# A change to a kernel

A Trainium2 kernel in raw Bass. Each change is traced through the code before it is run; then its result is given, and at the end why.

## The inputs

From the reference program:

~~~python
kernel_name = 'mk_perceiver_d1_seqx_r8_b17c1d'
~~~

The reference program's inputs, by name, type and shape:

~~~text
x: float32 [2, 128, 128]
ctx_1024: float32 [2, 2048, 128]
L0_xattn_Wq: float32 [128, 128]
L0_xattn_bq: float32 [128]
L0_xattn_Wk: float32 [128, 128]
L0_xattn_bk: float32 [128]
L0_xattn_Wv: float32 [128, 128]
L0_xattn_bv: float32 [128]
L0_xattn_Wo: float32 [128, 128]
L0_xattn_bo: float32 [128]
L0_attn_qkv_w: float32 [384, 128]
L0_attn_proj_w: float32 [128, 128]
L0_attn_proj_b: float32 [128]
L0_attn_slopes: float32 [16]
L0_ffn_keys: float32 [16, 128]
L0_ffn_w1: float32 [16, 512, 128]
L0_ffn_b1: float32 [16, 512]
L0_ffn_w2: float32 [16, 128, 512]
L0_ffn_b2: float32 [16, 128]
L0_ffn_rw: float32 [16, 128]
L0_ffn_rb: float32 [16]
~~~

## The kernel

This version passes the check below. Parts that the changes do not touch are left out, as marked.

~~~python
import math
import numpy as np
import concourse.bass as bass
from concourse import mybir
from contextlib import ExitStack
B, S, D, H = 2, 128, 128, 16
DK = D // H
CTX = 2048
E, F, TOP = 16, 512, 4
FC = F // 128
NK = CTX // 128
PAIRS = H // 2
GH = 4
NG = H // GH
HALF = 64
M_ROWS = 3
TERM0 = 16
TERMS = [(0, 0), (0, 1), (0, 2), (1, 0), (1, 1), (2, 0)]
K_RUNS = [(0, 3), (3, 2), (5, 1)]
SCALE = DK ** -0.5
LN_EPS = 1e-5
CLIP = 1e-12
MAX_BIAS = 8.0
ONES2 = 0x3F803F80
def build(nc, x, ctxT, wq, wk, wv, wo, bqk, bv, bo, qkvw, projw, projb, slopes,
          keysT, w1, b1, w2, b2, rwT, rb, ident_in, blocks_in, rot_in, dist_in, tri_in, quart_in, sumrow_in, sel3_in, out):
    fp32, bf16, i32 = mybir.dt.float32, mybir.dt.bfloat16, mybir.dt.int32
    ALU, ACT, AX = mybir.AluOpType, mybir.ActivationFunctionType, mybir.AxisListType
    with ExitStack() as es:
        def sb(name, shape, dt=fp32):
            return es.enter_context(nc.sbuf_tensor(name, shape, dt))
        def sem(name):
            return es.enter_context(nc.semaphore(name))
# ... lines 34 to 37 left out
        rot = sb("rot", [128, 2, DK])
        dist = sb("dist", [128, 128])
        tri = sb("tri", [128, E, E])
        quart = sb("quart", [128, GH])
        sumrow = sb("sumrow", [128, GH])
        xs = sb("xs", [128, B, D])
        cT = sb("cT", [128, B, CTX])
        wqs, wks, wvs, wos = (sb(n, [128, 128]) for n in ("wqs", "wks", "wvs", "wos"))
        qkvs = sb("qkvs", [128, 3 * D])
        projs = sb("projs", [128, D])
        cols = sb("cols", [128, 2])
        bvB, boB, pbB, slB = (sb(n, [128, w]) for n, w in (("bvB", D), ("boB", D), ("pbB", D), ("slB", H)))
        w1s = sb("w1s", [128, E * F])
        b1s = sb("b1s", [128, E * FC])
        b2s = sb("b2s", [E, D])
        keys_s, rw_s = sb("keys_s", [128, E]), sb("rw_s", [128, E])
        rb_s = sb("rb_s", [1, E])
        kst = sb("kst", [128, B, PAIRS, CTX], bf16)
        kf = sb("kf", [128, CTX])
        kr = sb("kr", [128, 2, 1024])
        kmx = sb("kmx", [128, B * H])
        vau = sb("vau", [128, B * NK, H, DK + 1])
        qst = sb("qst", [128, PAIRS, 2, B * S], bf16)
        qf = sb("qf", [128, B * S])
        qr = sb("qr", [128, B * S])
        qp = sb("qp", [128, len(TERMS), B * S], bf16)
        NE = 4
        ex = sb("ex", [128, NE, 512])
        mx2 = sb("mx2", [128, B, H, 2])
        mx = sb("mx", [128, B, H])
        ngm = sb("ngm", [128, GH])
        ngr = sb("ngr", [128, GH])
        mpad = sb("mpad", [128, 2, GH // 2, 128], bf16)
        oS = sb("oS", [128, B, 512])
# ... lines 72 to 74 left out
        mv = sb("mv", [128, B, 2])
        rstd = sb("rstd", [128, B])
        xn = sb("xn", [128, B, D])
        xT = sb("xT", [128, B * S])
        rec = sb("rec", [128, B, H])
        cn = sb("cn", [128, B, D])
# ... lines 81 to 115 left out
        parts_d = nc.dram_tensor("parts_d", [2 * B, 2, 3, DK * PAIRS, 1024], bf16).ap()
        qparts_d = nc.dram_tensor("qparts_d", [2, len(TERMS), DK * PAIRS, B * S], bf16).ap()
        kflat = kst[:].rearrange("p b r k -> p (b r k)").bitcast(fp32)
        w2s = kflat[:, 0:E * FC * D].rearrange("p (n d) -> p n d", d=D)
        sc = [kflat[:, 10240 + 2048 * i:12288 + 2048 * i].rearrange("p (h k) -> p h k", h=H) for i in range(B)]
        pT = [cT[:, b, :].rearrange("p (h k) -> p h k", h=H) for b in range(B)]
        cflat = cT[:].rearrange("p b k -> p (b k)")
        rope = [kflat[:, 8192 + 512 * n:8704 + 512 * n].rearrange("p (b n) -> p b n", b=B) for n in range(3)]
        rankw = [kflat[:, 10240 + 512 * n:10752 + 512 * n].rearrange("p (b e f) -> p b e f", b=B, e=E) for n in range(2)]
        kq = ex[:, 0:B, :].rearrange("p b (h k) -> p b h k", h=GH)
        xsq = qsq
        yT = kflat[:, 12288:12544]
        fe, fC = kr[:, 0, 0:512], kr[:, 0, 512:1024]
        kp = w1s[:, 0:6144].bitcast(bf16).rearrange("p (n t k) -> p n t k", n=2 * B, t=3)
        ksq = ex[:].rearrange("p n k -> p (n k)").bitcast(bf16).rearrange("p (n k) -> p n k", n=2 * NG)
        kfs = [kf[:], w1s[:, 6144:8192]]
        alibi = kf[:].rearrange("p (h k) -> p h k", h=H)
        hid = [cflat[:, 1024 * i:1024 * (i + 1)].rearrange("p (f t) -> p f t", f=FC) for i in range(4)]
        ps = es.enter_context(nc.psum_tensor("ps", [128, 8, 512], fp32))
        d_x, d_w, d_wq, d_wv, d_q, d_wt, d_w2, d_out, d_const, d_bl, d_bv = (sem("d_" + n) for n in (
            "x", "w", "wq", "wv", "q", "wt", "w2", "out", "const", "bl", "bv"))
        d_c = [sem(f"d_c{n}") for n in range(2 * B)]
        d_kb = [sem(f"d_kb{n}") for n in range(2 * B)]
        d_kd = [sem(f"d_kd{n}") for n in range(2 * B)]
        d_qd = sem("d_qd")
        d_fg, d_fc, d_fs = sem("d_fg"), sem("d_fc"), sem("d_fs")
        s = {n: sem("s_" + n) for n in (
            "dve", "pool", "act", "pe", "init", "rstd", "xn", "xT", "xTc", "q", "qf", "qparts", "kproj", "kfe", "kcast", "kr", "kparts",
            "ksq", "kn", "kmx", "v", "vau", "unitA", "redA", "mpad", "mT", "mrow", "scB", "exp", "pv",
            "blk", "kmxT", "ones", "v2", "zb", "va", "selb", "wp3", "w3c", "xe", "nrm", "redn", "lowa", "okc", "tab", "alibi", "qkv", "rope", "qkT", "qkTc", "s2", "sc2", "ex2", "pT", "pTd", "pTa",
            "pv2", "cn2", "gprep", "lgt", "lgs", "rex", "wts", "wTp", "wTc", "up", "gelu", "wb", "mul", "down", "y", "yc", "yt",
            "f_C", "f_Cc", "f_sc", "f_ex", "f_max", "f_pv", "f_add", "f_end", "f_clr",
            "oS", "oT", "bnd", "low", "cnt", "flag", "cn", "cnT", "cnTc", "o", "x1")}
        block = es.enter_context(nc.Block())
        def units():
            return [(8 * g + GH * f + j, g // NG, GH * (g % NG) + j, f)
                    for g in range(B * NG) for f in range(2) for j in range(GH)]
        UNITS = units()
        def turn_bank(g):
            return 7 if g <= NG else 6
        N_CONST = 17
        LEAD = 2
        LAG = 2
# ... lines 159 to 161 left out
        def bad_rows(eng):
            eng.wait_ge(s["flag"], 1)
            return eng.value_load(flag[0:1, 0:1], min_val=0, max_val=128)
# ... lines 165 to 183 left out
        def _(sp):
            sp.dma_start(wks[:], wk).then_inc(d_w, 16)
            sp.dma_start(cT[:, 0, 0:1024], ctxT[0, :, 0:1024]).then_inc(d_c[0], 16)
            sp.dma_start(xs[:], x.rearrange("b s d -> s b d")).then_inc(d_x, 16)
            sp.dma_start(cols[:, 0:2], bqk).then_inc(d_w, 16)
            sp.dma_start(ident[:], ident_in).then_inc(d_x, 16)
            sp.dma_start(wqs[:], wq).then_inc(d_wq, 16)
            sp.dma_start(cT[:, 0, 1024:CTX], ctxT[0, :, 1024:CTX]).then_inc(d_c[1], 16)
            sp.dma_start(cT[:, 1, 0:1024], ctxT[1, :, 0:1024]).then_inc(d_c[2], 16)
            sp.dma_start(wvs[:], wv).then_inc(d_wv, 16)
            sp.dma_start(cT[:, 1, 1024:CTX], ctxT[1, :, 1024:CTX]).then_inc(d_c[3], 16)
            def parts_out(n):
                sp.wait_ge(s["kparts"], n + 1)
                for a in range(2):
                    sp.dma_start(parts_d[n, a].rearrange("t r n -> r t n"), kp[HALF * a:HALF * a + HALF, n]).then_inc(d_kd[n], 16)
            def stack(n):
                b, k0 = n // 2, 1024 * (n % 2)
                sp.wait_ge(s["ones"], n + 1)
                sp.wait_ge(d_kd[n], 32)
                for a in range(2):
                    for t0, m in K_RUNS:
                        r0 = HALF * a + TERM0 + DK * t0
                        sp.dma_start(kst[r0:r0 + DK * m, b, :, k0:k0 + 1024],
                                     parts_d[n, a, 0:m].rearrange("t (d p) n -> (t d) p n", d=DK)).then_inc(d_kb[n], 16)
            sp.wait_ge(s["qparts"], 1)
            for a in range(2):
                sp.dma_start(qparts_d[a].rearrange("t r n -> r t n"), qp[HALF * a:HALF * a + HALF]).then_inc(d_qd, 16)
            parts_out(0)
            sp.wait_ge(s["init"], 1)
            sp.wait_ge(d_qd, 32)
            for a in range(2):
                r0 = HALF * a + TERM0
                sp.dma_start(qst[r0:HALF * a + HALF, :, a, :],
                             qparts_d[a].rearrange("t (d p) n -> (t d) p n", d=DK)).then_inc(d_q, 16)
            for n in range(2 * B):
                if n + 1 < 2 * B:
                    parts_out(n + 1)
                stack(n)
            for n in range(2 * B):
                sp.wait_ge(d_kd[n], 32)
            for n in range(4):
                sp.dma_start(w1s[:, n * E * F // 4:(n + 1) * E * F // 4], w1[:, n * E * F // 4:(n + 1) * E * F // 4])\
                    .then_inc(d_wt, 16)
            clip_moves(sp)
# ... lines 228 to 234 left out
        def _(pool):
            chain = [0]
            def link(ins):
                chain[0] += 1
                ins.then_inc(s["pool"], 1)
                pool.wait_ge(s["pool"], chain[0])
            def rstds(n):
                pool.wait_ge(s["rstd"], 2 * n + 1)
                pool.tensor_tensor(rstd[:], rstd[:], expo[:, 0:B], ALU.pow).then_inc(s["rstd"], 1)
            pool.dma_start(blocks[:], blocks_in).then_inc(d_bl, 16)
            pool.dma_start(bvB[:], bv.broadcast_to([128, D])).then_inc(d_bv, 16)
            def ones(n):
                pool.memset(kst[:, n // 2, :, 1024 * (n % 2):1024 * (n % 2) + 1024].bitcast(i32), ONES2).then_inc(s["ones"], 1)
# ... lines 248 to 255 left out
            link(pool.memset(vau[:, :, :, DK:DK + 1], 1.0))
            pool.sem_inc(s["init"], 1)
            for n in range(B * NK // 4):
                if n == 0:
                    pool.wait_ge(d_bv, 16)
                pool.wait_ge(s["va"], n + 1)
                v4 = vau[:, 4 * n:4 * n + 4, :, 0:DK]
                pool.tensor_tensor(v4, v4, bvB[:].rearrange("p (h d) -> p h d", h=H).unsqueeze(1).broadcast_to([128, 4, H, DK]),
                                   ALU.add).then_inc(s["vau"], 1)
            pool.wait_ge(s["nrm"], 1)
            n32 = nrm[:].rearrange("p b h -> p (b h)")
            pool.tensor_tensor(n32, n32, expo[:, 32:64], ALU.pow).then_inc(s["nrm"], 1)
            for dst, src in ((wos[:], wo), (boB[:], bo.broadcast_to([128, D])), (qkvs[:], qkvw), (projs[:], projw),
                             (pbB[:], projb.broadcast_to([128, D])), (slB[:], slopes.broadcast_to([128, H])),
                             (rot[:], rot_in), (dist[:], dist_in), (tri[:], tri_in), (quart[:], quart_in), (sumrow[:], sumrow_in),
                             (b1s[:], b1), (b2s[:], b2), (keys_s[:], keysT), (rw_s[:], rwT), (rb_s[:], rb), (sel3[:], sel3_in)):
                pool.dma_start(dst, src).then_inc(d_const, 16)
            pool.wait_ge(d_const, 16 * N_CONST)
            link(pool.tensor_scalar(sl8[:], slB[:], MAX_BIAS, None, ALU.mult))
            pool.wait_ge(s["kparts"], 2 * B)
            link(pool.tensor_tensor(alibi, dist[:].unsqueeze(1).broadcast_to([128, H, 128]),
                                    sl8[:].unsqueeze(2).broadcast_to([128, H, 128]), ALU.mult))
            link(pool.memset(neg[:], -1.0))
            link(pool.tensor_scalar(gk[:], keys_s[:], 2.0, None, ALU.mult))
            link(pool.tensor_tensor(gk[:], gk[:], rw_s[:], ALU.add))
            link(pool.tensor_tensor(ksq2[:], keys_s[:], keys_s[:], ALU.mult))
            pool.sem_inc(s["tab"], 1)
            rstds(1)
            rstds(2)
        @block.vector
        def _(dve):
            chain = [0]
            def link(ins):
                chain[0] += 1
                ins.then_inc(s["dve"], 1)
                dve.wait_ge(s["dve"], chain[0])
            def layer_norm(n):
                for b in range(B):
                    last = dve.bn_stats(st[:, b, :], xs[:, b, :])
                link(last)
                for b in range(B):
                    last = dve.bn_aggr(mv[:, b, :], st[:, b, :])
                link(last)
                dve.tensor_scalar(rstd[:], mv[:, :, 1], LN_EPS, None, ALU.add).then_inc(s["rstd"], 1)
                dve.wait_ge(s["rstd"], 2 * n + 2)
                for b in range(B):
                    last = dve.tensor_scalar(xn[:, b, :], xs[:, b, :], mv[:, b, 0:1], rstd[:, b:b + 1],
                                             ALU.subtract, ALU.mult)
                last.then_inc(s["xn"], 1)
                dve.wait_ge(s["xT"], n + 1)
                dve.tensor_copy(xT[:], ps[:, 7, 0:B * S]).then_inc(s["xTc"], 1)
            dve.memset(qst[:].bitcast(i32), 0).then_inc(s["init"], 1)
            dve.wait_ge(d_x, 32)
            link(dve.tensor_copy(identb[:], ident[:]))
            layer_norm(0)
            dve.wait_ge(d_w, 16 * 2)
            dve.wait_ge(s["q"], 1)
            link(dve.tensor_scalar(qf[:], ps[:, 7, 0:B * S], cols[:, 0:1], None, ALU.add))
            link(dve.tensor_copy(qp[:, 0:3, :], qf[:].unsqueeze(1).broadcast_to([128, 3, B * S])))
            link(dve.tensor_tensor(qr[:], qf[:], qp[:, 0, :], ALU.subtract))
            link(dve.tensor_copy(qp[:, 3:5, :], qr[:].unsqueeze(1).broadcast_to([128, 2, B * S])))
            dve.tensor_tensor(qp[:, 5, :], qr[:], qp[:, 3, :], ALU.subtract).then_inc(s["qparts"], 1)
            dve.wait_ge(d_bl, 16)
            dve.tensor_copy(blocksb[:], blocks[:]).then_inc(s["blk"], 1)
            for n in range(2 * B):
                kn = kfs[n // 2][:, 1024 * (n % 2):1024 * (n % 2) + 1024]
                if n >= 2:
                    dve.wait_ge(s["kparts"], n - 1)
                dve.wait_ge(s["kfe"], 2 * (n + 1))
                link(dve.tensor_tensor(kr[:, n % 2], kn, kp[:, n, 0, :], ALU.subtract))
                link(dve.tensor_copy(kp[:, n, 1, :], kr[:, n % 2]))
                dve.tensor_tensor(kp[:, n, 2, :], kr[:, n % 2], kp[:, n, 1, :], ALU.subtract).then_inc(s["kparts"], 1)
            def norms_max():
                dve.wait_ge(s["kn"], 1)
                dve.tensor_reduce(out=kmx[:].rearrange("p (b h) -> p b h", b=B), in_=ps[:, 6, :].rearrange("p (b c h) -> p b h c", b=B, h=H),
                                  axis=AX.X, op=ALU.max).then_inc(s["kmx"], 1)
                dve.wait_ge(s["kmx"], 1)
                dve.memset(ps[:, 6, :], 0.0).then_inc(s["zb"], 1)
                dve.tensor_tensor(qsq[:], qf[:], qf[:], ALU.mult)
                dve.tensor_scalar(blbk[:], blocks[:], cols[:, 1:2], None, ALU.mult)
            def norms_over_all():
                dve.wait_ge(s["kmxT"], 1)
                link(dve.tensor_reduce(out=kmaxc[:], in_=ps[0:B * H, 7, 0:128], axis=AX.X, op=ALU.max))
                dve.tensor_scalar(kbc[:], kmaxc[:].broadcast_to([B * H, 128]), 1.02, None, ALU.mult).then_inc(s["bnd"], 1)
            def bound_terms():
                dve.wait_ge(s["bnd"], 2)
                bnd = [ps[:, 7, 256 + B * H * t:256 + B * H * (t + 1)].rearrange("p (b h) -> p b h", b=B) for t in range(3)]
                link(dve.tensor_copy(sumq[:], bnd[0]))
                link(dve.tensor_copy(qbk[:], bnd[2]))
                dve.tensor_tensor(nrm[:], sumq[:], bnd[1], ALU.mult).then_inc(s["nrm"], 1)
                dve.wait_ge(s["nrm"], 1)
                dve.memset(ps[:, 7, :], 0.0).then_inc(s["zb"], 1)
            def maxima(n):
# ... lines 349 to 353 left out
                if u % 8 == 7:
                    g = u // 8
                    hs = slice(GH * (g % NG), GH * (g % NG) + GH)
                    dve.wait_ge(s["redA"], u + 1)
                    link(dve.tensor_tensor(mx[:, b, hs], mx2[:, b, hs, 0], mx2[:, b, hs, 1], ALU.max))
                    link(dve.tensor_scalar(ngm[:], mx[:, b, hs], -1.0, None, ALU.mult))
                    if g == 0:
                        dve.wait_ge(s["init"], 2)
                    m = mpad[:, g % 2].rearrange("p r (a c) -> p (r a) c", a=2)
                    link(dve.tensor_copy(m[:, :, 0], ngm[:]))
                    link(dve.tensor_tensor(ngr[:], ngm[:], m[:, :, 0], ALU.subtract))
                    link(dve.tensor_copy(m[:, :, 1], ngr[:]))
                    dve.tensor_tensor(m[:, :, 2], ngr[:], m[:, :, 1], ALU.subtract).then_inc(s["mpad"], 1)
            def rows(g):
                b, r = g // NG, 2 * (g % NG)
                dve.wait_ge(s["mT"], g + 1)
                for a in range(2):
                    last = dve.tensor_copy(
                        qst[HALF * a:HALF * a + M_ROWS, r:r + 2, a, b * S:(b + 1) * S],
                        ps[HALF * a:HALF * a + M_ROWS, turn_bank(g), 0:128].bitcast(bf16).rearrange("p (r n) -> p r n", r=2))
                last.then_inc(s["mrow"], 1)
            def normalise(b, bank, before):
                dve.wait_ge(s["oT"], before + b + 1)
                o = ps[:, bank, :].rearrange("p (n g c) -> p n g c", n=NG, g=GH)
                r4 = rec[:, b, :].rearrange("p (n g) -> p n g", n=NG)
                link(dve.reciprocal(r4, o[:, :, :, DK]))
                dve.tensor_tensor(cn[:, b, :].rearrange("p (n g d) -> p n g d", n=NG, g=GH), o[:, :, :, 0:DK],
                                  r4.unsqueeze(3).broadcast_to([128, NG, GH, DK]), ALU.mult).then_inc(s["cn"], 1)
            def sums(b):
                dve.wait_ge(s["pv"], NK * NG * (b + 1))
                dve.tensor_copy(oS[:, b, :], ps[:, 6 + b, :]).then_inc(s["oS"], 1)
# ... lines 385 to 398 left out
            dve.wait_ge(s["nrm"], 2)
            link(dve.tensor_tensor(low[:], qbk[:], nrm[:], ALU.subtract))
            link(dve.tensor_tensor(low[:], low[:], mx[:], ALU.subtract))
            dve.sem_inc(s["lowa"], 1)
            for b in range(B):
# ... lines 404 to 410 left out
            dve.wait_ge(s["cnt"], 2)
            dve.tensor_scalar(flag[:], ps[0:1, 7, 0:1], -1.0, 128.0, ALU.mult, ALU.add).then_inc(s["flag"], 1)
            with dve.If(bad_rows(dve)):
                dve.memset(facc[:], 0.0).then_inc(s["f_clr"], 1)
                with dve.Fori(0, B) as b:
                    with dve.Fori(0, NG) as n:
                        g = b * NG + n
                        dve.wait_ge(s["f_C"], g + 1)
                        dve.tensor_scalar(fC, ps[:, 2, :], CLIP, None, ALU.mult).then_inc(s["f_Cc"], 1)
                        with dve.Fori(0, NK) as c:
                            it = g * NK + c
# ... lines 422 to 426 left out
                            for j in range(GH):
                                q = slice(32 * j, 32 * j + DK + 1)
                                last = dve.tensor_tensor(facc[q, :], facc[q, :], ps[q, 1, 0:128], ALU.add)
                            last.then_inc(s["f_add"], 1)
                            dve.wait_ge(s["f_add"], it + 1)
# ... lines 432 to 439 left out
            dve.wait_ge(d_const, 16 * N_CONST)
            link(dve.tensor_tensor(xs[:], xs[:], boB[:].unsqueeze(1).broadcast_to([128, B, D]), ALU.add))
            link(dve.tensor_tensor(xs[:], xs[:], ps[:, 6, 0:B * D].rearrange("p (b d) -> p b d", b=B), ALU.add))
            layer_norm(1)
            for b in range(B):
# ... lines 445 to 449 left out
                for a in range(2):
                    dve.tensor_tensor(t[:, :, a], qk[:, :, a], cs[:, a].unsqueeze(1).broadcast_to(h2), ALU.mult)
                    last = dve.tensor_tensor(u[:, :, a], qk[:, :, 1 - a], sn[:, a].unsqueeze(1).broadcast_to(h2), ALU.mult)
                link(last)
                dve.tensor_tensor(rope[2][:, b, :], rope[0][:, b, :], rope[1][:, b, :], ALU.add).then_inc(s["rope"], 1)
            for b in range(B):
                dve.wait_ge(s["qkT"], b + 1)
                dve.tensor_copy(qT[:, b, :], ps[:, 6 + b, 0:128])
                dve.tensor_tensor(kq[:, b], ps[:, 6 + b, 128:256].unsqueeze(1).broadcast_to([128, GH, 128]),
                                  quart[:].unsqueeze(2).broadcast_to([128, GH, 128]), ALU.mult).then_inc(s["qkTc"], 1)
            dve.wait_ge(s["tab"], 1)
            def weights_back(u):
                dve.wait_ge(s["pT"], u + 1)
                dve.tensor_copy(pT[u // NG][:, 4 * (u % NG):4 * (u % NG) + 4, :],
                                ps[:, u, :].rearrange("p (h k) -> p h k", h=4)).then_inc(s["pTd"], 1)
            for u in range(B * NG):
                b, hs = u // NG, slice(GH * (u % NG), GH * (u % NG) + GH)
                dve.wait_ge(s["s2"], u + 1)
                link(dve.scalar_tensor_tensor(out=sc[b][:, hs, :].rearrange("p h k -> p (h k)"), in0=ps[:, u, :], scalar=SCALE,
                                              in1=alibi[:, hs, :].rearrange("p h k -> p (h k)"), op0=ALU.mult, op1=ALU.add))
                link(dve.tensor_reduce(out=sm[:, b, hs], in_=sc[b][:, hs, :], axis=AX.X, op=ALU.max))
                dve.tensor_scalar(sm[:, b, hs], sm[:, b, hs], -1.0, None, ALU.mult).then_inc(s["sc2"], 1)
                if u >= 2 and u % 2 == 0:
                    weights_back(u - 2)
# ... lines 474 to 480 left out
            dve.tensor_copy(cnT[:], ps[:, 3, 0:B * S]).then_inc(s["cnTc"], 1)
            link(dve.tensor_tensor(xs[:], xs[:], pbB[:].unsqueeze(1).broadcast_to([128, B, D]), ALU.add))
            dve.wait_ge(s["o"], 2)
            link(dve.tensor_tensor(xs[:], xs[:], ps[:, 2, 0:B * D].rearrange("p (b d) -> p b d", b=B), ALU.add))
            layer_norm(2)
            dve.wait_ge(s["xTc"], 3)
            dve.tensor_tensor(xsq[:], xT[:], xT[:], ALU.mult).then_inc(s["lgs"], 1)
            dve.wait_ge(s["lgt"], 1)
            link(dve.tensor_copy(lg[:], ps[:, 7, 256:256 + B * E].rearrange("p (b e) -> p b e", b=B)))
            link(dve.tensor_reduce(out=lmx[:], in_=lg[:], axis=AX.X, op=ALU.max))
            dve.tensor_tensor(wr[:], lg[:], lmx[:].unsqueeze(2).broadcast_to([128, B, E]), ALU.subtract).then_inc(s["rex"], 1)
            gt, eq = rankw
            for b in range(B):
                f_ = lg[:, b].unsqueeze(1).broadcast_to([128, E, E])
                e_ = lg[:, b].unsqueeze(2).broadcast_to([128, E, E])
                dve.tensor_tensor(gt[:, b], f_, e_, ALU.is_gt)
                last = dve.tensor_tensor(eq[:, b], f_, e_, ALU.is_equal)
# ... lines 498 to 501 left out
            link(dve.tensor_tensor(gt.rearrange("p b e f -> p (b e f)"), gt.rearrange("p b e f -> p (b e f)"),
                                   eq.rearrange("p b e f -> p (b e f)"), ALU.add))
            link(dve.tensor_reduce(out=rk[:], in_=gt, axis=AX.X, op=ALU.add))
            dve.wait_ge(s["rex"], 2)
            link(dve.scalar_tensor_tensor(out=wr[:], in0=rk[:], scalar=TOP - 0.5, in1=wr[:], op0=ALU.is_lt, op1=ALU.mult))
            link(dve.tensor_reduce(out=wsum[:], in_=wr[:], axis=AX.X, op=ALU.add))
            link(dve.reciprocal(wsum[:], wsum[:]))
            link(dve.tensor_tensor(wr[:], wr[:], wsum[:].unsqueeze(2).broadcast_to([128, B, E]), ALU.mult))
            link(dve.tensor_copy(wr3[:, :, 0, :], wr[:]))
            link(dve.tensor_tensor(wrr[:], wr[:], wr3[:, :, 0, :], ALU.subtract))
            link(dve.tensor_copy(wr3[:, :, 1, :], wrr[:]))
            dve.tensor_tensor(wr3[:, :, 2, :], wrr[:], wr3[:, :, 1, :], ALU.subtract).then_inc(s["wts"], 1)
            dve.wait_ge(s["wTp"], 1)
            dve.tensor_copy(w3T[:], ps[0:3 * E, 5, 0:B * S // 2].bitcast(bf16)).then_inc(s["wTc"], 1)
            dve.wait_ge(s["wTp"], 2)
            dve.tensor_copy(wT[:], ps[0:E, 7, 0:B * S]).then_inc(s["wTc"], 1)
            for e in range(E):
                dve.wait_ge(s["gelu"], FC * (e + 1))
                dve.wait_ge(s["wb"], e + 1)
                dve.tensor_tensor(hid[e % 4], hid[e % 4],
                                  ps[:, 4 + e % 2, 0:B * S].unsqueeze(1).broadcast_to([128, FC, B * S]), ALU.mult)\
                    .then_inc(s["mul"], 1)
            dve.wait_ge(s["y"], 1)
            dve.tensor_copy(yT, ps[:, 6, 0:B * S]).then_inc(s["yc"], 1)
            dve.wait_ge(s["yt"], 1)
            dve.tensor_tensor(xs[:], xs[:], ps[:, 7, 0:B * D].rearrange("p (b d) -> p b d", b=B), ALU.add).then_inc(s["x1"], 1)
        @block.scalar
        def _(act):
            act.wait_ge(s["pool"], 1)
            act.activation(zero[:, 0:B], expo[:, 0:B], ACT.Exp)
            act.wait_ge(d_w, 16 * 2)
            def k_piece(u):
                n = u // 2
                h = slice(512 * (u % 2), 512 * (u % 2) + 512)
                act.wait_ge(s["kproj"], u + 1)
                act.activation(kp[:, n, 0, h], ps[:, u % 4, :], ACT.Identity, bias=cols[:, 1:2])
                act.activation(kfs[n // 2][:, 512 * (u % 4):512 * (u % 4) + 512], ps[:, u % 4, :], ACT.Identity,
                               bias=cols[:, 1:2]).then_inc(s["kfe"], 1)
                act.activation(ksq[:, u, :], ps[:, u % 4, :], ACT.Square).then_inc(s["ksq"], 1)
            def v_piece(n):
                act.wait_ge(s["v"], n + 1)
                act.activation(vau[:, 4 * n:4 * n + 4, :, 0:DK], ps[:, 4 + n % 2, :].rearrange("p (c h d) -> p c h d", c=4, h=H),
                               ACT.Copy).then_inc(s["va"], 1)
            for n in range(B * NG + 4):
                if n < B * NG:
                    k_piece(n)
                if n >= 4:
                    v_piece(n - 4)
            for g in range(B * NG):
                for c in range(NK):
                    n = NK * g + c
                    act.wait_ge(s["scB"], n + 1)
                    if n >= NE:
                        act.wait_ge(s["pv"], n - NE + 1)
                    act.activation(ex[:, n % NE, :], ps[:, 4 + n % 2, :], ACT.Exp, scale=SCALE).then_inc(s["exp"], 1)
            act.wait_ge(s["lowa"], 1)
            act.activation(nrm[:], low[:], ACT.Exp, scale=SCALE).then_inc(s["okc"], 1)
            with act.If(bad_rows(act)):
                with act.Fori(0, B * NG * NK) as it:
                    act.wait_ge(s["f_sc"], it + 1)
                    act.activation(fe, ps[:, 0, :], ACT.Exp, scale=SCALE).then_inc(s["f_ex"], 1)
            act.wait_ge(d_const, 16 * N_CONST)
            act.activation(sel3b[:], sel3[:], ACT.Copy).then_inc(s["selb"], 1)
# ... lines 565 to 569 left out
            def weights_back(u):
                act.wait_ge(s["pT"], u + 1)
                act.activation(pT[u // NG][:, 4 * (u % NG):4 * (u % NG) + 4, :], ps[:, u, :].rearrange("p (h k) -> p h k", h=4),
                               ACT.Copy).then_inc(s["pTa"], 1)
            for u in range(B * NG):
                b = u // NG
                act.wait_ge(s["sc2"], u + 1)
                for h in range(GH * (u % NG), GH * (u % NG) + GH):
                    last = act.activation(sc[b][:, h, :], sc[b][:, h, :], ACT.Exp, bias=sm[:, b, h:h + 1])
                last.then_inc(s["ex2"], 1)
                if u >= 2 and u % 2 == 0:
# ... lines 581 to 584 left out
            for e in range(E):
                if e >= 4:
                    act.wait_ge(s["down"], e - 3)
                for n in range(FC):
                    act.wait_ge(s["up"], 2 * e + n // 2 + 1)
                    act.activation(hid[e % 4][:, n, :], ps[:, (2 * e + n // 2) % 4, 256 * (n % 2):256 * (n % 2) + 256], ACT.Gelu,
                                   bias=b1s[:, FC * e + n:FC * e + n + 1]).then_inc(s["gelu"], 1)
        @block.tensor
        def _(pe):
            cTf = cT[:].rearrange("p b k -> p (b k)")
            def norms(u):
                pe.wait_ge(s["ksq"], u + 1)
                if u == 0:
                    pe.wait_ge(s["blk"], 1)
                for c in range(4):
                    c0 = H * (4 * u + c)
                    last = pe.matmul(ps[:, 6, c0:c0 + H], ksq[:, u, 128 * c:128 * c + 128], blocksb[:], start=True, stop=True)
                if u == B * NG - 1:
                    last.then_inc(s["kn"], 1)
            def norms_turned():
                pe.wait_ge(s["kmx"], 1)
                pe.transpose(ps[0:B * H, 7, 0:128], kmx[:], ident[:]).then_inc(s["kmxT"], 1)
            def bound():
                pe.wait_ge(s["bnd"], 1)
                pe.matmul(ps[:, 7, 256 + B * H:256 + 2 * B * H], kbc[:], ident[0:B * H, 0:B * H], start=True, stop=True)
                for b in range(B):
                    c0 = 256 + H * b
                    pe.matmul(ps[:, 7, c0:c0 + H], qsq[:, b * S:(b + 1) * S], blocks[:], start=True, stop=True)
                    c0 += 2 * B * H
                    last = pe.matmul(ps[:, 7, c0:c0 + H], qf[:, b * S:(b + 1) * S], blbk[:], start=True, stop=True)
                last.then_inc(s["bnd"], 1)
            def keys(u):
                pe.wait_ge(d_c[u // 2], 16)
                if u >= 4:
                    pe.wait_ge(s["ksq"], u - 3)
                pe.matmul(ps[:, u % 4, :], wks[:], cTf[:, 512 * u:512 * u + 512], start=True, stop=True)\
                    .then_inc(s["kproj"], 1)
            def vals(n):
                if n >= 2:
                    pe.wait_ge(s["va"], n - 1)
                pe.wait_ge(d_wv, 16)
                for j in range(4):
                    c = 4 * n + j
                    last = pe.matmul(ps[:, 4 + n % 2, 128 * j:128 * j + 128], cTf[:, 128 * c:128 * c + 128], wvs[:],
                                     start=True, stop=True)
                last.then_inc(s["v"], 1)
            pe.wait_ge(d_w, 16 * 2)
            keys(0)
            keys(1)
            pe.wait_ge(s["xn"], 1)
            for b in range(B):
                last = pe.transpose(ps[:, 7, b * S:(b + 1) * S], xn[:, b, :], ident[:])
            last.then_inc(s["xT"], 1)
            keys(2)
            pe.wait_ge(s["xTc"], 1)
            pe.wait_ge(d_wq, 16)
            pe.matmul(ps[:, 7, 0:B * S], wqs[:], xT[:], start=True, stop=True).then_inc(s["q"], 1)
            keys(3)
            for n in range(4):
                vals(n)
                keys(4 + n)
            def unit(n):
                u, b, h, f = UNITS[n]
                if u == 0:
                    pe.wait_ge(d_q, 32)
                    pe.wait_ge(s["ksq"], NG * B)
                if u % 32 in (0, GH):
                    pe.wait_ge(d_kb[2 * b + f], 32 * len(K_RUNS))
                if u >= 2:
                    pe.wait_ge(s["redA"], u - 1)
                for j in range(2):
                    k0 = 1024 * f + 512 * j
                    last = pe.matmul(ps[:, 2 * (u % 2) + j, :], qst[:, h // 2, h % 2, b * S:(b + 1) * S],
                                     kst[:, b, h // 2, k0:k0 + 512], start=True, stop=True)
                last.then_inc(s["unitA"], 1)
            def turn(g):
                pe.wait_ge(s["mpad"], g + 1)
                if g:
                    pe.wait_ge(s["mrow"], g)
                else:
                    pe.wait_ge(s["zb"], 2)
                if g == NG + 1:
                    pe.wait_ge(s["oS"], 1)
                for r in range(2):
                    last = pe.transpose(ps[:, turn_bank(g), 64 * r:64 * r + 64].bitcast(bf16), mpad[:, g % 2, r, :], identb[:])
                last.then_inc(s["mT"], 1)
# ... lines 671 to 697 left out
            def ahead(n):
                if n < len(UNITS):
                    unit(n)
                if n % 8 == 0 and n:
                    turn(n // 8 - 1)
            for nu in range(8 + LEAD):
# ... lines 704 to 711 left out
                if 3 <= nu < 3 + NG:
                    vals(NG + nu - 3)
            nu = 8 + LEAD
            for g in range(B * NG):
# ... lines 716 to 724 left out
            def turn_sums(b):
                for n in range(NG):
                    last = pe.transpose(ps[:, 4 + b, 128 * n:128 * n + 128], oS[:, b, 128 * n:128 * n + 128], ident[:])
                return last
# ... lines 729 to 734 left out
            with pe.If(bad_rows(pe)):
                pe.wait_ge(d_const, 16 * N_CONST)
                pe.sem_inc(s["f_pv"], 1)
                with pe.Fori(0, B * NG) as g:
                    pe.wait_ge(d_fg, (g + 1) * 48)
                    for j in range(GH):
                        last = pe.matmul(ps[:, 2, 128 * j:128 * j + 128], sumrow[:, j:j + 1].broadcast_to([128, 128]), fo[:],
                                         start=True, stop=True)
                    last.then_inc(s["f_C"], 1)
# ... lines 744 to 767 left out
            def turn_norm(n):
                pe.wait_ge(s["xn"], n + 1)
                for b in range(B):
                    last = pe.transpose(ps[:, 7, b * S:(b + 1) * S], xn[:, b, :], ident[:])
                last.then_inc(s["xT"], 1)
                pe.wait_ge(s["xTc"], n + 1)
            turn_norm(1)
            for b in range(B):
                pe.matmul(ps[:, 4 + b, 0:3 * D], xT[:, b * S:(b + 1) * S], qkvs[:], start=True, stop=True).then_inc(s["qkv"], 1)
            for b in range(B):
                pe.wait_ge(s["rope"], b + 1)
# ... lines 779 to 781 left out
            for b in range(B):
                pe.wait_ge(s["qkTc"], B if b else 1)
                for n in range(NG):
                    r = slice(32 * n, 32 * n + 32)
                    if b == 1 and n == 0:
                        pe.wait_ge(s["v2"], B)
# ... lines 788 to 802 left out
            def turn_sums2(b):
                pe.wait_ge(s["oS"], B + b + 1)
                for n in range(NG):
                    last = pe.transpose(ps[:, 4 * b + 1, 128 * n:128 * n + 128], oS[:, b, 128 * n:128 * n + 128], ident[:])
                last.then_inc(s["oT"], 1)
# ... lines 808 to 829 left out
            def up(e):
                if e >= 2:
                    pe.wait_ge(s["gelu"], FC * (e - 1))
                pe.wait_ge(d_wt, 16 * 4)
                for n in range(FC):
                    f0 = F * e + 128 * n
                    last = pe.matmul(ps[:, (2 * e + n // 2) % 4, 256 * (n % 2):256 * (n % 2) + 256], w1s[:, f0:f0 + 128], xT[:],
                                     start=True, stop=True)
                    if n % 2:
                        last.then_inc(s["up"], 1)
            def weights(e):
                if e >= 2:
                    pe.wait_ge(s["mul"], e - 1)
                if e == 1:
                    pe.wait_ge(s["wTc"], 2)
                pe.matmul(ps[:, 4 + e % 2, 0:B * S], sel3b[:, e:e + 1].broadcast_to([3 * E, 128]), w3T[:], start=True, stop=True)\
                    .then_inc(s["wb"], 1)
            def down(e):
                pe.wait_ge(s["mul"], e + 1)
                for n in range(FC):
                    last = pe.matmul(ps[:, 6, 0:B * S], w2s[:, FC * e + n, :], hid[e % 4][:, n, :],
                                     start=(e == 0 and n == 0), stop=False)
                last.then_inc(s["down"], 1)
            up(0)
            pe.wait_ge(s["lgs"], 1)
            for b in range(B):
                o = ps[:, 7, 256 + E * b:256 + E * (b + 1)]
                pe.matmul(o, xsq[:, b * S:(b + 1) * S], neg[:, 0:E], start=True, stop=False)
                pe.matmul(o, neg[:], ksq2[:], start=False, stop=False)
                pe.matmul(o, xT[:, b * S:(b + 1) * S], gk[:], start=False, stop=False)
                last = pe.matmul(o, onec[0:1, :], rb_s[:], start=False, stop=True)
            last.then_inc(s["lgt"], 1)
# ... lines 862 to 884 left out
ROWS = np.arange(D).reshape(PAIRS, 2, DK).transpose(1, 2, 0).reshape(D)
def shape_tables():
    ident = np.eye(128, dtype=np.float32)
    blocks = np.eye(H, dtype=np.float32)[ROWS // DK]
    inv = (np.float32(1.0) / np.float32(10000.0) ** (np.arange(0, DK, 2, dtype=np.float32) / np.float32(DK)))
    freqs = np.arange(S, dtype=np.float32)[:, None] * inv[None, :].astype(np.float32)
    sin, cos = np.sin(freqs), np.cos(freqs)
    rot = np.stack([np.concatenate([cos, cos], 1), np.concatenate([-sin, sin], 1)], 1).astype(np.float32)
    pos = np.arange(S, dtype=np.float32)
    dist = np.minimum(pos[None, :] - pos[:, None], 0).astype(np.float32)
    tri = np.broadcast_to(np.tril(np.ones((E, E), np.float32), -1)[None], (128, E, E)).copy()
    quart = np.tile(np.repeat(np.eye(GH, dtype=np.float32), DK, axis=0), (NG, 1))
    sumrow = np.zeros((128, GH), np.float32)
    sumrow[32 * np.arange(GH) + DK, np.arange(GH)] = 1
    return {"ident": ident, "blocks": blocks, "rot": rot, "dist": dist, "tri": tri, "quart": quart, "sumrow": sumrow, "sel3": np.tile(np.eye(E, dtype=np.float32), (3, 1)),}
def kernel(**inputs):
# ... lines 901 to 906 left out
    arrays = {
        "x": i["x"],
        "ctxT": i["ctx_1024"].transpose(0, 2, 1),
        "wq": i[p + "Wq"][ROWS].T, "wk": i[p + "Wk"][ROWS].T, "wv": i[p + "Wv"].T, "wo": i[p + "Wo"].T,
        "bqk": _np.stack([i[p + "bq"][ROWS], i[p + "bk"][ROWS]], axis=1), "bv": i[p + "bv"][None], "bo": i[p + "bo"][None],
        "qkvw": i["L0_attn_qkv_w"].T, "projw": i["L0_attn_proj_w"].T, "projb": i["L0_attn_proj_b"][None],
        "slopes": i["L0_attn_slopes"][None],
# ... lines 914 to 922 left out
    for name, a in arrays.items():
        feed["in_" + name] = _np.ascontiguousarray(a)
        args.append(nc.dram_tensor("in_" + name, a.shape, _mybir.dt.from_np(a.dtype), kind="ExternalInput").ap())
    args.append(nc.dram_tensor("out_x", (B, S, D), _mybir.dt.float32, kind="ExternalOutput").ap())
# ... lines 927 to 929 left out
~~~

## The check

Each version is built for the chip and then run in the instruction-level simulator with its race detector on. The run must end, and the outputs must be finite and agree with the reference within bounds. A version can fail by a data race, a semaphore race, a deadlock, NaN or inf, wrong values, a read of memory that it has not written, or a refusal by the build. The simulator fills memory that was never written with NaN and refuses most reads of bytes that still belong to an earlier tile. The race detector takes semaphore waits and drains, with what follows from them, as order. Queue order serves between TensorE's matmuls and transposes, except in the row-tile case below; on another engine it does not order a compute instruction's write after an earlier compute instruction's read, whatever the distance. It also counts as data races, when nothing orders them, two engines on one PSUM bank and 32-partition quadrant, reads included; two matmuls from different row tiles of one tiling mode into one bank and quadrant; and two Pool instructions in which different Q7 cores both read or both write the same 16 partitions, the cores being counted from each operand's start partition. A wait on an engine's compute instruction covers its earlier compute instructions. Most reads of SBUF or PSUM bytes last written under another tensor's name are refused, padding included.

## Change 1, to the kernel above

~~~diff
--- before.py
+++ after.py
@@ -53,7 +53,7 @@
         keys_s, rw_s = sb("keys_s", [128, E]), sb("rw_s", [128, E])
         rb_s = sb("rb_s", [1, E])
         kst = sb("kst", [128, B, PAIRS, CTX], bf16)
-        kf = sb("kf", [128, CTX])
+        alibi = sb("alibi", [128, H, 128])
         kr = sb("kr", [128, 2, 1024])
         kmx = sb("kmx", [128, B * H])
         vau = sb("vau", [128, B * NK, H, DK + 1])
@@ -128,8 +128,6 @@
         fe, fC = kr[:, 0, 0:512], kr[:, 0, 512:1024]
         kp = w1s[:, 0:6144].bitcast(bf16).rearrange("p (n t k) -> p n t k", n=2 * B, t=3)
         ksq = ex[:].rearrange("p n k -> p (n k)").bitcast(bf16).rearrange("p (n k) -> p n k", n=2 * NG)
-        kfs = [kf[:], w1s[:, 6144:8192]]
-        alibi = kf[:].rearrange("p (h k) -> p h k", h=H)
         hid = [cflat[:, 1024 * i:1024 * (i + 1)].rearrange("p (f t) -> p f t", f=FC) for i in range(4)]
         ps = es.enter_context(nc.psum_tensor("ps", [128, 8, 512], fp32))
         d_x, d_w, d_wq, d_wv, d_q, d_wt, d_w2, d_out, d_const, d_bl, d_bv = (sem("d_" + n) for n in (
@@ -140,7 +138,7 @@
         d_qd = sem("d_qd")
         d_fg, d_fc, d_fs = sem("d_fg"), sem("d_fc"), sem("d_fs")
         s = {n: sem("s_" + n) for n in (
-            "dve", "pool", "act", "pe", "init", "rstd", "xn", "xT", "xTc", "q", "qf", "qparts", "kproj", "kfe", "kcast", "kr", "kparts",
+            "dve", "pool", "act", "pe", "init", "rstd", "xn", "xT", "xTc", "q", "qf", "qparts", "kproj", "k0", "kcast", "kr", "kparts",
             "ksq", "kn", "kmx", "v", "vau", "unitA", "redA", "mpad", "mT", "mrow", "scB", "exp", "pv",
             "blk", "kmxT", "ones", "v2", "zb", "va", "selb", "wp3", "w3c", "xe", "nrm", "redn", "lowa", "okc", "tab", "alibi", "qkv", "rope", "qkT", "qkTc", "s2", "sc2", "ex2", "pT", "pTd", "pTa",
             "pv2", "cn2", "gprep", "lgt", "lgs", "rex", "wts", "wTp", "wTc", "up", "gelu", "wb", "mul", "down", "y", "yc", "yt",
@@ -205,10 +203,10 @@
                         r0 = HALF * a + TERM0 + DK * t0
                         sp.dma_start(kst[r0:r0 + DK * m, b, :, k0:k0 + 1024],
                                      parts_d[n, a, 0:m].rearrange("t (d p) n -> (t d) p n", d=DK)).then_inc(d_kb[n], 16)
+            parts_out(0)
             sp.wait_ge(s["qparts"], 1)
             for a in range(2):
                 sp.dma_start(qparts_d[a].rearrange("t r n -> r t n"), qp[HALF * a:HALF * a + HALF]).then_inc(d_qd, 16)
-            parts_out(0)
             sp.wait_ge(s["init"], 1)
             sp.wait_ge(d_qd, 32)
             for a in range(2):
@@ -272,8 +270,7 @@
                 pool.dma_start(dst, src).then_inc(d_const, 16)
             pool.wait_ge(d_const, 16 * N_CONST)
             link(pool.tensor_scalar(sl8[:], slB[:], MAX_BIAS, None, ALU.mult))
-            pool.wait_ge(s["kparts"], 2 * B)
-            link(pool.tensor_tensor(alibi, dist[:].unsqueeze(1).broadcast_to([128, H, 128]),
+            link(pool.tensor_tensor(alibi[:], dist[:].unsqueeze(1).broadcast_to([128, H, 128]),
                                     sl8[:].unsqueeze(2).broadcast_to([128, H, 128]), ALU.mult))
             link(pool.memset(neg[:], -1.0))
             link(pool.tensor_scalar(gk[:], keys_s[:], 2.0, None, ALU.mult))
@@ -308,23 +305,28 @@
             dve.wait_ge(d_x, 32)
             link(dve.tensor_copy(identb[:], ident[:]))
             layer_norm(0)
-            dve.wait_ge(d_w, 16 * 2)
-            dve.wait_ge(s["q"], 1)
-            link(dve.tensor_scalar(qf[:], ps[:, 7, 0:B * S], cols[:, 0:1], None, ALU.add))
-            link(dve.tensor_copy(qp[:, 0:3, :], qf[:].unsqueeze(1).broadcast_to([128, 3, B * S])))
+            def k_parts(n):
+                k3 = [kp[:, n, t, :] for t in range(3)]
+                rest = kr[:, n % 2]
+                dve.wait_ge(s["k0"], 2 * (n + 1))
+                if n == 0:
+                    dve.wait_ge(d_w, 16 * 2)
+                if n >= 2:
+                    dve.wait_ge(s["kparts"], n - 1)
+                dve.scalar_tensor_tensor(out=rest, in0=ps[:, 2 * (n % 2):2 * (n % 2) + 2, :].rearrange("p a k -> p (a k)"),
+                                         scalar=cols[:, 1:2], in1=k3[0], op0=ALU.add, op1=ALU.subtract).then_inc(s["kr"], 1)
+                dve.wait_ge(s["kr"], n + 1)
+                link(dve.tensor_copy(k3[1], rest))
+                dve.tensor_tensor(k3[2], rest, k3[1], ALU.subtract).then_inc(s["kparts"], 1)
+            k_parts(0)
+            dve.wait_ge(s["qf"], 2)
             link(dve.tensor_tensor(qr[:], qf[:], qp[:, 0, :], ALU.subtract))
             link(dve.tensor_copy(qp[:, 3:5, :], qr[:].unsqueeze(1).broadcast_to([128, 2, B * S])))
             dve.tensor_tensor(qp[:, 5, :], qr[:], qp[:, 3, :], ALU.subtract).then_inc(s["qparts"], 1)
             dve.wait_ge(d_bl, 16)
             dve.tensor_copy(blocksb[:], blocks[:]).then_inc(s["blk"], 1)
-            for n in range(2 * B):
-                kn = kfs[n // 2][:, 1024 * (n % 2):1024 * (n % 2) + 1024]
-                if n >= 2:
-                    dve.wait_ge(s["kparts"], n - 1)
-                dve.wait_ge(s["kfe"], 2 * (n + 1))
-                link(dve.tensor_tensor(kr[:, n % 2], kn, kp[:, n, 0, :], ALU.subtract))
-                link(dve.tensor_copy(kp[:, n, 1, :], kr[:, n % 2]))
-                dve.tensor_tensor(kp[:, n, 2, :], kr[:, n % 2], kp[:, n, 1, :], ALU.subtract).then_inc(s["kparts"], 1)
+            for n in range(1, 2 * B):
+                k_parts(n)
             def norms_max():
                 dve.wait_ge(s["kn"], 1)
                 dve.tensor_reduce(out=kmx[:].rearrange("p (b h) -> p b h", b=B), in_=ps[:, 6, :].rearrange("p (b c h) -> p b h c", b=B, h=H),
@@ -530,23 +532,37 @@
             act.wait_ge(s["pool"], 1)
             act.activation(zero[:, 0:B], expo[:, 0:B], ACT.Exp)
             act.wait_ge(d_w, 16 * 2)
-            def k_piece(u):
-                n = u // 2
-                h = slice(512 * (u % 2), 512 * (u % 2) + 512)
+            def k_first(u):
                 act.wait_ge(s["kproj"], u + 1)
-                act.activation(kp[:, n, 0, h], ps[:, u % 4, :], ACT.Identity, bias=cols[:, 1:2])
-                act.activation(kfs[n // 2][:, 512 * (u % 4):512 * (u % 4) + 512], ps[:, u % 4, :], ACT.Identity,
-                               bias=cols[:, 1:2]).then_inc(s["kfe"], 1)
+                act.activation(kp[:, u // 2, 0, 512 * (u % 2):512 * (u % 2) + 512], ps[:, u % 4, :], ACT.Identity,
+                               bias=cols[:, 1:2]).then_inc(s["k0"], 1)
+            def k_square(u):
                 act.activation(ksq[:, u, :], ps[:, u % 4, :], ACT.Square).then_inc(s["ksq"], 1)
             def v_piece(n):
                 act.wait_ge(s["v"], n + 1)
                 act.activation(vau[:, 4 * n:4 * n + 4, :, 0:DK], ps[:, 4 + n % 2, :].rearrange("p (c h d) -> p c h d", c=4, h=H),
                                ACT.Copy).then_inc(s["va"], 1)
-            for n in range(B * NG + 4):
-                if n < B * NG:
-                    k_piece(n)
-                if n >= 4:
-                    v_piece(n - 4)
+            def k_pieces(n):
+                for u in (2 * n, 2 * n + 1):
+                    k_first(u)
+                for u in (2 * n, 2 * n + 1):
+                    k_square(u)
+            k_pieces(0)
+            k_first(2)
+            act.wait_ge(s["q"], 1)
+            act.activation(qf[:], ps[:, 7, 0:B * S], ACT.Identity, bias=cols[:, 0:1]).then_inc(s["qf"], 1)
+            act.activation(qp[:, 0:3, :], ps[:, 7, 0:B * S].unsqueeze(1).broadcast_to([128, 3, B * S]), ACT.Identity,
+                           bias=cols[:, 0:1]).then_inc(s["qf"], 1)
+            k_first(3)
+            k_square(2)
+            k_square(3)
+            v_piece(0)
+            k_pieces(2)
+            v_piece(1)
+            v_piece(2)
+            k_pieces(3)
+            for n in range(3, B * NG):
+                v_piece(n)
             for g in range(B * NG):
                 for c in range(NK):
                     n = NK * g + c
@@ -617,6 +633,7 @@
                 pe.wait_ge(d_c[u // 2], 16)
                 if u >= 4:
                     pe.wait_ge(s["ksq"], u - 3)
+                    pe.wait_ge(s["kr"], u // 2 - 1)
                 pe.matmul(ps[:, u % 4, :], wks[:], cTf[:, 512 * u:512 * u + 512], start=True, stop=True)\
                     .then_inc(s["kproj"], 1)
             def vals(n):
@@ -640,14 +657,20 @@
             pe.wait_ge(d_wq, 16)
             pe.matmul(ps[:, 7, 0:B * S], wqs[:], xT[:], start=True, stop=True).then_inc(s["q"], 1)
             keys(3)
-            for n in range(4):
-                vals(n)
-                keys(4 + n)
+            vals(0)
+            keys(4)
+            keys(5)
+            vals(1)
+            vals(2)
+            keys(6)
+            keys(7)
+            vals(3)
             def unit(n):
                 u, b, h, f = UNITS[n]
                 if u == 0:
                     pe.wait_ge(d_q, 32)
                     pe.wait_ge(s["ksq"], NG * B)
+                    pe.wait_ge(s["kr"], 2 * B)
                 if u % 32 in (0, GH):
                     pe.wait_ge(d_kb[2 * b + f], 32 * len(K_RUNS))
                 if u >= 2:
~~~

### Trace

**Step 1. The diff, hunk by hunk.**
- `kf` [128, 2048] fp32 is removed. `alibi` [128, 16, 128] fp32 becomes its own tensor.
- The views `kfs` (on `kf` and `w1s[:, 6144:8192]`) and `alibi` are removed.
- Semaphore name `kfe` becomes `k0`. The name `kr` was already in the list.
- SP: `parts_out(0)` moves ahead of the wait on `qparts`.
- Pool: the wait `kparts >= 2 * B` before the alibi product goes, and the output is `alibi[:]`.
- DVE: new `k_parts(n)` reads PSUM banks 2(n%2) and 2(n%2)+1, writes `kr` and `kp` terms 1 and 2, and increments `kr` and `kparts`. The making of `qf` and `qp[:, 0:3]` leaves DVE.
- ACT: `k_piece` splits into `k_first` and `k_square`. The `qf`/`qp` work reads bank 7 and increments `qf`. The order of pieces is written out.
- PE: `keys(u)`, u >= 4, also waits on `kr`. The order of `vals` and `keys` changes. `unit(0)` waits `kr >= 4`.

**Step 2. Space, names and the alibi table.**
`kf` took 2048 × 4 = 8192 bytes per partition, and `alibi` takes 16 × 128 × 4 = 8192. Growth is zero. Pool writes `alibi` under its own name after `d_const`, through `link`, before `sem_inc(s["tab"], 1)`. DVE waits `tab >= 1` before reading `alibi[:, hs, :]`. The removed wait protected only the old aliasing with `kf`, and nothing shares the new bytes. The number of semaphore names is unchanged. This closes.

**Step 3. Is SP stuck by the new order?**
`parts_out(0)` waits `kparts >= 1`. DVE gives that at the end of `k_parts(0)`, which needs `k0 >= 2`, `d_w >= 32` and the end of `layer_norm(0)`. The loads of `wks`, `cT`, `xs`, `cols` and the rest are issued by SP before this wait, and `blocks` comes from Pool. `qparts` follows on DVE. No cycle.

**Step 4. PE and ACT order, by hand.**
- PE: keys 0 and 1, xT transposes (`xn >= 1`), keys 2, q, keys 3, vals 0, keys 4.
- ACT: first 0, 1; squares 0, 1; first 2; q; first 3; squares 2, 3; v 0. All of these need only `kproj` up to 4, `q` 1 and `v` 1, given before keys 4.
- keys(4) waits `ksq >= 1`, `kr >= 1`; keys(5) waits `ksq >= 2`, `kr >= 5//2 - 1 = 1`. DVE reaches `kr` 1 without needing either.
- vals(2) waits `va >= 1`, given by `v_piece(0)`. keys(6) waits `ksq >= 3`, `kr >= 2`; keys(7) waits `ksq >= 4`, `kr >= 2`. DVE's `k_parts(1)` needs `k0 >= 4`, `qf >= 2` and `d_bl`.
- vals(3) waits `va >= 2`, given by `v_piece(1)`, which ACT reaches after `k_pieces(2)`, which needs `kproj >= 6`, already issued.
- `unit(0)` waits `ksq >= 8` and `kr >= 4`, both reachable from keys 7.

No deadlock in the printed part.

**Step 5. Query operands.**
ACT reads bank 7 after `q >= 1`. DVE's last read of bank 7, the `xT` copy, increments `xTc`, which PE waits on before the q matmul. DVE uses `qf` and `qp` only after `qf >= 2`. ACT may read PSUM as fp32 and write bf16 to SBUF. The next printed bank 7 write follows `kmx`, which DVE raises after `qf >= 2`. This closes.

**Step 6. New DVE operands.**
`scalar_tensor_tensor` takes `in0` from PSUM, [128, 1024] over two banks, `in1` from `kp` and the scalar from `cols`. Only one tensor input is in PSUM, which the Trainium skill's "PSUM — Partial Sum Buffer" page allows for VectorE. The result goes to `kr[:, n % 2]` and is read after `kr >= n + 1`. For n = 2 the write over `kr[:, 0]` follows `kparts >= 1`, which covers its last reader. `kp[:, n, 0]` is written by ACT and covered by `k0 >= 2(n+1)`.

**Step 7. Does PE overwrite a bank still being read?**
keys(4) writes bank 0. Its readers are first 0 and square 0 on ACT, covered by `ksq >= 1`, and DVE's part 0, covered by `kr >= 1`. keys(7) writes bank 3: `ksq >= 4`, `kr >= 2`. `unit(0)` reuses banks 0 and 1 after `ksq >= 8` and `kr >= 4`. PE writes are ordered after both readers.

**Step 8. Are the two readers ordered against each other?**
Before the change DVE subtracted from the SBUF copy `kfs`, so ACT was the only reader of banks 0 to 3 here. Now for n = 0:
- ACT: `k_first(0)`, `k_first(1)` raise `k0` to 2. Then `act.activation(ksq[:, u, :], ps[:, u % 4, :], ACT.Square)` reads bank 0 for u = 0 and bank 1 for u = 1. `k_square` has no wait.
- DVE: after `dve.wait_ge(s["k0"], 2)` it reads `ps[:, 0:2, :]`, which is banks 0 and 1, all partitions.

The wait `k0 >= 2` covers the two first activations and not the squares behind them. Could another chain order square 0 before DVE's read? DVE has waited on `d_x`, `rstd`, `xT`, `d_w`. PE raised `xT` after keys 0, keys 1 and `xn`, with no `ksq` wait. Pool's `rstd` depends on DVE. None passes through `ksq`. The reverse order would need ACT to wait on `kr` or a follower before the squares; its waits are `pool`, `d_w`, `kproj` 1 and 2, and PE's matmuls for those come before any DVE signal. Neither direction exists.

**Step 9. The other trips.**
For n = 1, `k0 >= 4` covers squares 0 and 1 (earlier on ACT) but not squares 2 and 3, which read banks 2 and 3 straight after `k_first(3)`. DVE's `k_parts(1)` reads the same banks, and its waits `qf >= 2` and `d_bl` do not cover those squares. For n = 2, ACT squares 4 and 5 read banks 0 and 1 after `k0` = 6, while `k_parts(2)` reads them. For n = 3, squares 6 and 7 stand likewise against banks 2 and 3. All four trips have the unordered pair.

**Step 10. Does it count though both are reads?**
The PSUM page of the Trainium skill says that ScalarE and VectorE on one bank and quadrant at once collide, reads against reads included, with wrong data for the readers. The check counts two engines on one bank and quadrant as a data race. In trip 0 DVE may arrive late, after `layer_norm(0)`, so the squares may be over in time; that is timing and not order. In trips 2 and 3 both are released by the same `k0` increment, so real overlap is likely if DVE is free by then.

**Step 11. Left-out lines.**
The lines of `scores`, `values`, `attend`, `maxima` and `clip_moves` are left out in part. They cannot add order between DVE's read in `k_parts` and ACT's squares, whose lines are all printed.

**Step 12. Weighing.**
No build, space or deadlock fault appears, and values would be right if the accesses were apart. The one fault is ACT's `k_square` and DVE's `scalar_tensor_tensor` on the same PSUM banks and quadrants, unordered in all four trips, first at banks 0 and 1. The forecast is a data race by PSUM bank conflict.

Verdict before the run: it fails with a data race (chance of passing: 5 in 100).

### Result

The version failed with a data race.

~~~text
PsumBankConflict: PSUM bank conflict (core 0): DVE READ(ps) and the earlier Activation READ(ps) both use PSUM bank 0, partitions 0-31, and nothing orders them: the earlier instruction is Activation instruction #4 and engine DVE is only synchronized with Activation instructions through #3.
Prior Instruction I-965 : ACT Activation out=[dt.bfloat16@ex_set:[[4096, 128], [1, 512]]] in=[dt.float32@ps_set:[[4096, 128], [1, 512]], 0, 1, 0] func=ActivationFunctionType.Square  update:S[s_ksq]++1
Current Instruction I-339 : DVE TensorScalarPtr wait:S[d_w]>=32 out=[dt.float32@kr_set:[[2048, 128], [1, 1024]]] in=[dt.float32@ps_set:[[4096, 128], [1, 1024]], dt.float32@cols_set+1:[[2, 128], [1, 1]], dt.bfloat16@w1s_set:[[16384, 128], [1, 1024]]] op0=AluOpType.add reverse0=False op1=AluOpType.subtract reverse1=False apply_transpose=False is_tensor_scalar_addr=False is_scalar_tensor_tensor=True is_tensor_tensor_scan=False negate_second_output=False  update:S[s_kr]++1
~~~

## Trying a fix

Step 8 found this fault: I-965 is ACT's `k_square(0)` on bank 0, its instruction #4. I-339 is DVE's read in `k_parts(0)`, synchronized only through #3, the `k_first(1)` that brings `k0` to 2. Step 9 names the same gap for n = 1 to 3.

~~~diff
--- before.py
+++ after.py
@@ -310,4 +310,5 @@
                 rest = kr[:, n % 2]
                 dve.wait_ge(s["k0"], 2 * (n + 1))
+                dve.wait_ge(s["ksq"], 2 * (n + 1))
                 if n == 0:
                     dve.wait_ge(d_w, 16 * 2)
~~~

Each `k_parts(n)` now follows squares 2n and 2n + 1, the last ACT reads of its two banks, so all four trips are ordered. The new risk is a deadlock. Square 3 needs `q`, which follows `xTc`, raised before `k_parts(0)`. Squares 4 and 5 need `kr` 1, and squares 6 and 7 need `kr` 2, so no wait turns back on itself. Space and counts stay. A fault hidden in left-out lines remains possible. Chance of passing: 90 in 100.

The patched version passed the check.

The pass confirms that the added `ksq` wait orders every `k_parts(n)` after the squares on its banks, with no deadlock; the patched version was not run on a chip. The try calls these squares the last ACT reads of the two banks, which holds only within a trip: ACT reads banks 0 to 3 again in trips 2 and 3, behind `keys(4)` to `keys(7)`, which wait on `kr`. It cures the fault and keeps the change whole. What it gives up is the overlap of DVE's subtraction with the two squares. The `k0` wait beside it is now redundant. A wait on `kr` before the squares would be the other place to mend.

## Why change 1 failed

The deciding rule is that two engines on one PSUM bank and quadrant must be ordered, even read against read. It comes from the check, and the Trainium skill's "PSUM — Partial Sum Buffer" page agrees. Before the change DVE read the SBUF copy `kfs`, so ACT was the only reader of these banks in this phase.

A chip would be harmed too when the reads overlap: that page reports a hardware collision error and wrong read data for ScalarE reads against VectorE reads.

The trace in hindsight. The forecast was right, and by the real cause. Steps 8 and 9 decided it, and both hold on recount.

One side remark in step 10 is false: in trips 2 and 3 "both are released by the same `k0` increment". Only DVE waits on `k0`; `k_square` has no wait and simply follows the second `k_first` on ACT's queue. The finding does not need it.

The failing run confirms step 10's answer that two reads count. Its message, that nothing orders the two reads, agrees with step 11 for the first pair. Step 4's freedom from deadlock rests in part on lines that are not printed. The patched version ran to the end, which agrees with it, since the patch only adds a wait to the order that step 4 traced.

To carry over. When a change makes a second engine read a PSUM bank directly instead of an SBUF copy, list every access of the first engine to that bank in the same 32-partition quadrants, reads included, and check that waits, directly or through a chain, order each one against the new read, not just the access whose increment the new reader waits on.
